# A change to a kernel

A Trainium2 kernel in raw Bass. Each change is traced through the code before it is run; then its result is given, and at the end why.

## The inputs

From the reference program:

~~~python
kernel_name = 'mk_xattn_seq_d1_seqx_r4_994c63'
~~~

The reference program's inputs, by name, type and shape:

~~~text
x: float32 [4, 1024, 256]
ctx_1024: float32 [4, 154, 256]
L0_xattn_W_qkv: float32 [256, 768]
L0_xattn_W_self_out: float32 [256, 256]
L0_xattn_W_q: float32 [256, 256]
L0_xattn_W_kv: float32 [256, 512]
L0_xattn_W_cross_out: float32 [256, 256]
L0_xattn_W1: float32 [256, 1024]
L0_xattn_b1: float32 [1024]
L0_xattn_W2: float32 [1024, 256]
L0_xattn_b2: float32 [256]
L0_xattn_ln1_scale: float32 [256]
L0_xattn_ln1_bias: float32 [256]
L0_xattn_ln2_scale: float32 [256]
L0_xattn_ln2_bias: float32 [256]
L0_xattn_ln3_scale: float32 [256]
L0_xattn_ln3_bias: float32 [256]
~~~

## The kernel

This version passes the check below. Parts that the changes do not touch are left out, as marked.

~~~python
from contextlib import ExitStack
import concourse.bass as bass
from concourse import mybir
ALU = mybir.AluOpType
ACT = mybir.ActivationFunctionType
AX = mybir.AxisListType
F32 = mybir.dt.float32
BF16 = mybir.dt.bfloat16
F32R = mybir.dt.float32r
P = 128
EPS = 1e-6
MASKED = -1e30
LOWEST = -3e38
def decoder_block_kernel(
    nc, x, ctx_in, w_qkv, w_self_out, w_q, w_kv, w_cross_out, w1, b1, w2, b2,
    ln1_s, ln1_b, ln2_s, ln2_b, ln3_s, ln3_b, out,
):
    B, L, D = x.shape
    LX = ctx_in.shape[1]
    F = w1.shape[1]
    H, DK = 16, 16
    SCALE = float(DK) ** -0.5
    KC = D // P
    FC = F // P
    HF = 512
    TT = HF // P
    NV = DK + 1
    KPX = LX // 2
    NPART = 2
    HALF = P // 2
    KROWS = HALF - NPART
    RUNS = {"q": ((0, 0, 2, True), (2, 1, 1, False)), "k": ((0, 0, 2, False), (2, 0, 1, False))}
    def dram(name, shape, dt):
        return nc.dram_tensor(name, shape, dt, kind="Internal").ap()
# ... lines 35 to 43 left out
    def one(ap, i):
        return ap[bass.ds(i, 1)]
    def tokens(ap, b, hf):
        return one(ap, b).rearrange("b (h t p) d -> p (b h) t d", p=P, t=TT)[:, hf]
    with ExitStack() as ctx:
        def sb(name, shape, dt=F32):
            return ctx.enter_context(nc.sbuf_tensor(name, shape, dt))
        def sem(name):
            return ctx.enter_context(nc.semaphore(name))
        bank = ctx.enter_context(nc.psum_tensor("bank", [P, 8, HF], F32))
# ... lines 54 to 58 left out
        with ExitStack() as early:
            def sb_early(name, shape):
                return early.enter_context(nc.sbuf_tensor(name, shape, F32R))
# ... lines 62 to 76 left out
        VCOLS = (L // P) * 8 * NV + 32 - NV
# ... lines 78 to 89 left out
        mx = sb("mx", [P, 2, 2, 32])
        mxc = sb("mxc", [P, 2, 32])
        nm = sb("nm", [32, 2, NPART, P], F32R)
        oT = sb("oT", [P, 2, HF // 32, 32])
        oN = sb("oN", [P, 2, HF // 32, 32])
        oC = sb("oC", [P, 2, HF])
        with ExitStack() as room:
            def sb_room(name, shape, dt=F32):
                return room.enter_context(nc.sbuf_tensor(name, shape, dt))
            NPT = 16
# ... lines 100 to 118 left out
        HRING = 4
# ... lines 120 to 148 left out
        A, C, E = Dense("A", False, 4), Dense("C", True, 4), Dense("E", True, 0)
# ... lines 150 to 163 left out
        class Attention:
            def __init__(self, n, causal, nk, nkb, qp, kp_dram, v_dram, out_dram, s_banks, acc, m_banks,
# ... lines 166 to 173 left out
                for hf in range(2):
                    for kb in range(4 * (hf + 1) if causal else nkb):
                        lo = max(HF * hf, P * kb) if causal else HF * hf
                        self.steps.append((hf, kb, lo, HF * (hf + 1) - lo))
                self.NS = len(self.steps)
# ... lines 179 to 189 left out
                self.M0 = sum(gap < turn_at for gap in units_at)
                self.last = [max(s for s in range(self.NS) if self.steps[s][0] == hf) for hf in range(2)]
                self.diag = [s for s in range(self.NS) if causal and P * self.steps[s][1] >= HF * self.steps[s][0]]
                self.ND = 2 * len(self.diag)
# ... lines 194 to 211 left out
            def tile_use(self, v, n):
                if isinstance(v, int) and v == 0:
                    return n
                return (self.MT + 1) * v + n - (n < self.M0)
            def turn_use(self, v):
                return (self.MT + 1) * (v + 1) - 1 + self.M0 * (v < 4 * B - 1)
        SA = Attention("S", True, L, L // P, q_parts, k_parts, v_aug, self_ctx, [0, 1, 2], [3], [(4, 5), (6, 7)],
# ... lines 219 to 221 left out
        XA = Attention("X", False, LX, 2, qx_parts, kx_parts, vx_aug, cross_ctx, [0, 1, 4], [5], [(2, 3), (6, 7)],
                       units_at=(0, 8, 9, 11, 15, 17), turn_at=4, weigh_at=(1, 0, 3, 2),
                       sums_at=(5, 1), invert_at=(5, 2), back_at=(6, 5), divide_at=(3, 1))
        EARLY_UNITS, EARLY_SLOTS, EARLY_FROM = 1, 12, 20
# ... lines 226 to 229 left out
        EARLY_UNITS_X, EARLY_SLOTS_X, EARLY_FROM_X = 1, 5, 6
# ... lines 231 to 234 left out
        LAG = 2
        TAIL = LAG + 1
        PROBS_STEPS = NPT // 4
        def order_heads(copy, dst, src, c, done):
            for k in range(KC):
                for j in range(2):
                    copy(ordered(dst, k, c, j), heads(src, k, c, j)).then_inc(done, 1)
        def ordered(w, k, c, j):
            return w[:, k, P * c:P * c + P].rearrange("p (g j d a) -> p j g d a", g=2, j=2, d=DK)[:, j]
        def heads(w, k, c, j):
            return w[:, k, P * c:P * c + P].rearrange("p (a j g d) -> p j g d a", g=2, j=2, d=DK)[:, j]
        def keys_of(a, v):
            width = a.nkb * P
            at = 0 if a.causal else width * (v // 4)
            return k_st[v % 4][:, :, at:at + width]
        def unit_banks(a, use, ring):
            x, y = a.m_banks[use % ring]
            return bank[:, x:y + 1, :]
        def fill_stacks(eng, w, filled):
            eng.memset(q_st[w][:, :, :].rearrange("p i t -> p (i t)").bitcast(F32), 0.0).then_inc(filled, 1)
            eng.memset(k_st[w][:, :, :].rearrange("p i t -> p (i t)").bitcast(F32), 1.0).then_inc(filled, 1)
        def sequence(eng, a, slot):
            for q in range(4 * B * a.NS + max(TAIL, a.divide_at[1] + 1)):
                slot(q, 0)
        block = ctx.enter_context(nc.Block())
        @block.sync
        def _(sp):
            def load_x(ph, src, b, hf):
                sp.dma_start(xt[:, hf], tokens(src, b, hf)).then_inc(ph.x_in[hf], 16)
            def load_ctx(b):
                sp.dma_start(cx[:, :, :], one(ctx_in, b).rearrange("b (k p) d -> p (b k) d", p=KPX)).then_inc(cx_in, 16)
# ... lines 266 to 315 left out
            def load_stacks(a, v0, b, sides="qk"):
                w, u = v0 % 4, v0 // 2 + 2 * b
                for side, st, src in (("q", q_st, a.q_dram), ("k", k_st, a.k_dram)):
                    for j in range(2):
                        for r, first, count, repeated in RUNS[side] if side in sides else ():
                            rows = one(src, u).rearrange("u s (g j d a) t -> d (u s) g j (a t)", g=2, j=2, d=DK)[:, :, w % 2, j]
                            rows = (rows[:, first:first + 1].to_broadcast([DK, count, 2 * L]) if repeated
                                    else rows[:, first:first + count])
                            p0 = HALF * j + DK * r
                            sp.dma_start(st[w][p0:p0 + DK * count, :, :].bitcast(F32),
                                         rows.rearrange("d s (i t) -> d s i t", i=2)).then_inc(a.stack_in[w], 16)
            def load_values(a, v0, b):
                c = v0 % 4 // 2
                src = one(a.v_dram, v0 // 4 + b)
                if a.causal:
                    sp.dma_start(v_cur[c][:, 0:a.nkb * 8 * NV].rearrange("p (k e) -> p k e", k=a.nkb),
                                 src.rearrange("b (k p) (c e) -> p (b k) c e", p=P, c=2)[:, :, c]).then_inc(a.v_in[c], 16)
                else:
                    src = src.rearrange("b t (c e) -> t (b c) e", c=2)[:, c]
                    for k, (t0, t1) in enumerate(((0, P), (P, a.nk))):
                        sp.dma_start(v_cur[c][0:t1 - t0, 8 * NV * k:8 * NV * k + 8 * NV], src[t0:t1]).then_inc(a.v_in[c], 16)
            def rows(a, v0, b):
                par = v0 % 2
                sp.wait_ge(a.m_free, a.turn_use(v0) + 4 * b * (a.MT + 1) + 1)
                for j in range(2):
                    for c in range(NPART):
                        row = HALF * j + KROWS + c
                        sp.dma_start(q_st[v0 % 4][row:row + 1, :, :].rearrange("s a (q t) -> s (a q) t", t=P).bitcast(F32),
                                     nm[16 * j:16 * j + 16, par, c, :].bitcast(F32)).then_inc(a.rows_in[par], 16)
            for s in range(4):
                sp.wait_ge(A.parts_stored[s], 16 + 16 * 2)
            def first_stacks(hf):
                if hf == 0:
                    sp.wait_ge(ones_ok, 2)
                    load_stacks(SA, 0, 0)
            def second_stacks(hf):
                if hf == 0:
                    sp.wait_ge(st_filled, 2)
                    load_stacks(SA, 1, 0)
            def third_stacks(hf):
                if hf == 0:
                    rows(SA, 0, 0)
                    sp.wait_ge(st_filled, 4)
                    load_stacks(SA, 2, 0)
                else:
                    load_values(SA, 1, 0)
# ... lines 362 to 371 left out
                def store(v0, b):
                    u = v0 // 2 + 2 * b
                    for hf in range(2):
                        sp.wait_ge(a.oC_ready[hf], 1 + u + 1)
                        sp.dma_start(one(a.out_dram, u).rearrange("u p t -> p (u t)")[:, HF * hf:HF * hf + HF],
                                     oC[:, hf]).then_inc(a.oC_stored[hf], 16)
# ... lines 378 to 408 left out
            def load_dense(ph, src, cdram, b, hf):
                load_x(ph, src, b, hf)
                sp.dma_start(cT[:, hf], cdram[bass.ds(2 * b, 2)].rearrange("c p t -> p c t")[:, :, HF * hf:HF * hf + HF]
                             ).then_inc(ph.x_in[hf], 16)
            def first_c():
                for hf in range(2):
                    load_dense(C, x, self_ctx, 0, hf)
                for dst, src in ((w1_sb, w1), (w2_sb, w2)):
                    sp.dma_start(dst[:, :, :], src.rearrange("(k p) n -> p k n", p=P)).then_inc(w_ffn, 16)
# ... lines 418 to 421 left out
            def sums_c(b, hf, more):
                sp.wait_ge(C.xn_done, 2 + 2 * (2 * b + hf) + 2)
                sp.dma_start(tokens(x1_dram, b, hf), xn[:, hf]).then_inc(x1_stored[hf], 16)
                if more:
                    load_dense(C, x, self_ctx, b + 1, hf)
            def ahead_c():
                for hf in range(2):
                    sums_c(0, hf, True)
                sp.wait_ge(k_spare, 2)
                for v in range(2):
                    load_stacks(XA, v, 0, "k")
# ... lines 433 to 436 left out
            def products_c(b, hf):
                for c in range(2):
                    sp.wait_ge(C.lo_ready, 2 + 2 * (2 * b + hf) + c + 1)
                    sp.dma_start(one(qx_parts, 2 * b + c).rearrange("u s p t -> p (u s) t")[:, :, HF * hf:HF * hf + HF],
                                 parts_c[:, hf, c].bitcast(F32)).then_inc(C.parts_stored[2 * hf + c], 16)
# ... lines 442 to 462 left out
            def load_c(b, hf):
                sp.dma_start(cT[:, hf], cross_ctx[bass.ds(2 * b, 2)].rearrange("c p t -> p c t")[:, :, HF * hf:HF * hf + HF]
                             ).then_inc(c_in[hf], 16)
            def first_e():
                for hf in range(2):
                    load_x(E, x1_dram, 0, hf)
                    load_c(0, hf)
# ... lines 470 to 472 left out
            def store_e(b, left):
                for hf in range(2):
                    n = 2 * b + hf
                    if left > hf:
                        sp.wait_ge(E.xn_done, 2 + 2 * n + 4)
                        load_c(b + 1 + hf, 1 - hf)
                    sp.wait_ge(y_done, 2 + 2 * n + 2)
                    sp.dma_start(tokens(out, b, hf), xn[:, hf]).then_inc(y_stored[hf], 16)
                    if left:
                        load_x(E, x1_dram, b + 1, hf)
# ... lines 483 to 491 left out
        def _(pe):
            def transposes(ph, n, hf, b0):
                pe.wait_ge(ph.nx_ready, n + 1)
                for k in range(KC):
                    for t in range(TT):
                        last = pe.transpose(bank[:, b0 + k, P * t:P * t + P], nx[:, hf, t, P * k:P * k + P], ident[:, :])
                    last.then_inc(ph.tp_ready, 1)
            def project(dst, w, cols, src):
                for k in range(KC):
                    last = pe.matmul(dst, w[:, k, cols], src[:, k, :], start=(k == 0), stop=(k == KC - 1))
                return last
            def product(dst, terms, between=None):
                for j, (a_hi, a_lo, b_hi, b_lo) in enumerate(terms):
                    if between and j:
                        between(j - 1)
                    pe.matmul(dst, a_hi, b_lo, start=(j == 0), stop=False)
                    pe.matmul(dst, a_lo, b_hi, start=False, stop=False)
                    last = pe.matmul(dst, a_hi, b_hi, start=False, stop=(j == len(terms) - 1))
                return last
# ... lines 511 to 532 left out
            def turn(a, v0, b, ring):
                v, par = v0 + 4 * b, v0 % 2
                use, m = a.turn_use(v0) + 4 * b * (a.MT + 1), a.m_banks[a.turn_use(v0) % ring][0]
                if a.causal:
                    pe.wait_ge(a.mxc_ready, v + 1)
                pe.wait_ge(a.m_free, use - (min(a.M0, ring - 1) if v0 < 4 * B - 1 else 0))
                src = mxc[:, par] if a.causal else mx[:, par, 0]
                pe.transpose(bank[0:32, m, 0:P], src, ident[:, :]).then_inc(a.m_ready, 1)
            def first_tiles(a, tiles, ring):
                for v, n in tiles:
                    max_tile(a, v, 0, n, ring)
                    if v == 1 and n == a.M0 - 1:
                        turn(a, 0, 0, ring)
            pe.wait_ge(w_in, 16 * 8)
            pe.wait_ge(consts_ok, 1)
            def values_a(b, hf, i, between):
                pe.wait_ge(v_evac, 2 + 5 * b + 2 * hf + i)
                for t in range(2 * i, 2 * i + 2):
                    last = product(bank[:, 7, D * (t % 2):D * (t % 2) + D],
                                   [(nxT_hi[:, hf, k, P * t:P * t + P], nxT_lo[:, hf, k, P * t:P * t + P], wv_hi[:, k, :],
                                     wv_lo[:, k, :]) for k in range(KC)])
                    if t == 2 * i:
                        between(hf, 6 + 4 * i)
                last.then_inc(v_ready, 1)
                between(hf, 7 + 4 * i)
            def dense_a(b, more, early=None):
                def between(hf, j):
                    if early:
                        first_tiles(SA, early[EARLY_SLOTS * hf + j], EARLY_UNITS)
# ... lines 562 to 609 left out
                def scores(v0, b, s, i):
                    v, w = v0 + 4 * b, v0 % 4
                    hf, kb, lo, n = a.steps[s]
                    m = a.s_banks[(4 * (a.NS * v0 + s) + i) % a.SB]
                    if s == 0 and i == 0:
                        pe.wait_ge(a.rows_in[v0 % 2], 4 * 16 * (v0 // 2 + 2 * b + 1))
                    pe.wait_ge(a.exp_done, 4 * (a.NS * v + s) + i + 1)
                    rows = slice(HALF * (i % 2), HALF * (i % 2) + HALF)
                    pe.matmul(bank[:, m, 0:n], keys_of(a, v0)[rows, i // 2, P * kb:P * kb + P],
                              q_st[w][rows, i // 2, lo:lo + n], start=True, stop=True).then_inc(a.st_ready, 1)
# ... lines 620 to 655 left out
            def project_c(b, hf, i):
                n = 2 * b + hf
                pe.wait_ge(C.x_in[hf], 32 * b + 32)
                pe.wait_ge(C.xn_done, 2 + 2 * n + i - 1)
                for t in range(2 * i, 2 * i + 2):
                    for k in range(KC):
                        last = pe.matmul(bank[:, 4 + i, D * (t % 2):D * (t % 2) + D], cT[:, hf, k, P * t:P * t + P],
                                         wso_sb[:, k, :], start=(k == 0), stop=(k == KC - 1))
                last.then_inc(C.o_ready, 1)
            def ahead_c(step):
                if step == 3:
                    pe.wait_ge(SA.m_free, (SA.MT + 1) * 4 * B)
                    pe.wait_ge(w_late, 16 * 4)
                if step in (3, 7, 11, 15):
                    project_c(0, step // 8, step // 4 % 2)
            attention(SA, ahead_c)
            def dense_c(b, more, early=None):
                def between(hf, j):
                    if early:
                        first_tiles(XA, early[EARLY_SLOTS_X * hf + j], EARLY_UNITS_X)
                for hf in range(2):
                    n = 2 * b + hf
                    transposes(C, n, hf, 6)
                    between(hf, 0)
                    for i in range(2):
                        if more:
                            project_c(b + 1, hf, i)
                        between(hf, 1 + i)
                    pe.wait_ge(C.nxT_ready, 2 * n + 2)
                    for c in range(2):
                        pe.wait_ge(C.lo_ready, 2 + 2 * n + c - 1)
                        project(bank[:, c], wqx_sb, slice(P * c, P * c + P), nxT[:, hf]).then_inc(C.p_ready, 1)
                        between(hf, 3 + c)
# ... lines 689 to 696 left out
            def project_e(b, hf, i, o_bank=4):
                n = 2 * b + hf
                pe.wait_ge(c_lo, n + 1)
                pe.wait_ge(E.xn_done, 2 + 2 * n + i - 1)
                for t in range(2 * i, 2 * i + 2):
                    last = product(bank[:, o_bank + i, D * (t % 2):D * (t % 2) + D],
                                   [(cT_hi[:, hf, k, P * t:P * t + P], cT_lo[:, hf, k, P * t:P * t + P], wco_hi[:, k, :],
                                     wco_lo[:, k, :]) for k in range(KC)])
                last.then_inc(E.o_ready, 1)
            def ahead_e(step):
                if step == 2:
                    pe.wait_ge(XA.m_free, (XA.MT + 1) * 4 * B)
                    pe.wait_ge(w_low, 1)
                if step in (3, 4):
                    project_e(0, 0, step - 3, 2)
                if step == 7:
                    transposes(E, 0, 0, 2)
# ... lines 714 to 749 left out
            def scaled(ph, i, n, hf, b0):
                for k in range(KC):
                    act.wait_ge(ph.tp_ready, 2 * n + k + 1)
                    act.activation(nxT[:, hf, k, :], bank[:, b0 + k, :], ACT.Identity, bias=lnb_sb[:, i, k:k + 1],
                                   scale=lns_sb[:, i, k:k + 1]).then_inc(ph.nxT_ready, 1)
            def high(ph, use, dst, src):
                act.wait_ge(ph.p_ready, use + 1)
                act.copy(dst, src).then_inc(ph.hi_ready, 1)
            def values_a(b, hf, i):
                act.wait_ge(v_ready, 5 * b + 2 * hf + i + 1)
                for t in range(2 * i, 2 * i + 2):
                    last = act.copy(vst[:, hf, t, :, 0:DK],
                                    bank[:, 7, D * (t % 2):D * (t % 2) + D].rearrange("p (h d) -> p h d", d=DK))
                last.then_inc(v_evac, 1)
            def tokens_high(n, hf, k):
                act.wait_ge(A.nxT_ready, KC * n + k + 1)
                act.copy(nxT_hi[:, hf, k, :], nxT[:, hf, k, :]).then_inc(nxT_high_a, 1)
# ... lines 767 to 845 left out
            def context_high(b, hf):
                act.wait_ge(c_in[hf], 16 * b + 16)
                act.copy(cT_hi[:, hf], cT[:, hf]).then_inc(c_hi, 1)
            def ahead_e(step):
                if step == 0:
                    act.wait_ge(XA.st_ready, 4 * XA.NS * (4 * B - 3))
                    context_high(0, 0)
            attention(XA, ahead_e)
            def scaled_e(n, hf):
                scaled(E, 2, n, hf, 2)
                for k in range(KC):
                    act.wait_ge(E.nxT_ready, 2 * n + k + 1)
                    act.copy(nT_hi[:, hf, k, :], nxT[:, hf, k, :]).then_inc(nxT_high, 1)
            def dense_e(b, more):
                for hf in range(2):
                    n = 2 * b + hf
                    for f in range(FC):
                        act.wait_ge(h_ready, FC * n + f + 1)
                        act.wait_ge(h_lo, FC * n + f + 1)
                        act.activation(hT[:, f % HRING, :], bank[:, f % 2, :], ACT.Relu, bias=b1_sb[:, f:f + 1]).then_inc(h_evac, 1)
                        if f == 1 and (hf == 0 or more):
                            context_high(b + hf, 1 - hf)
                    if hf == 0 or more:
                        scaled_e(n + 1, 1 - hf)
            scaled_e(0, 0)
            act.wait_ge(w_high, 2)
            act.copy(w2_hi, w2_sb[:, :, :]).then_inc(w_high, 1)
            for b in range(B - 1):
                dense_e(b, True)
            dense_e(B - 1, False)
        @block.vector
        def _(dve):
            fill_stacks(dve, 0, ones_ok)
            dve.memset(vst[:, :, :, :, DK:NV].rearrange("p a t h e -> p (a t h) e"), 1.0).then_inc(ones_ok, 1)
            dve.memset(vstx[:, :, :, DK:NV].rearrange("p k h e -> p (k h) e"), 1.0).then_inc(ones_ok, 1)
            dve.memset(mx[:, :, :, :].rearrange("p a b c -> p (a b c)"), LOWEST).then_inc(ones_ok, 1)
            dve.memset(nx_mem[:, 2 * VCOLS - 32 + NV:2 * VCOLS], 0.0).then_inc(ones_ok, 1)
            dve.memset(partsx[:, :, :, LX:2 * P].rearrange("p c s t -> p (c s) t").bitcast(F32), 0.0).then_inc(ones_ok, 1)
            for ph, k in ((A, 10), (C, 2)):
                dve.sem_inc(ph.lo_ready, k)
            for ph in (C, E):
                dve.sem_inc(ph.xn_done, 2)
            dve.sem_inc(y_done, 2)
            for a in (SA, XA):
                dve.sem_inc(a.acc_free, 2)
                for hf in range(2):
                    dve.sem_inc(a.oC_ready[hf], 1)
            def moments(ph, src, n, hf):
                for t in range(TT):
                    last = dve.bn_stats(stats[:, hf, t, :], src[:, hf, t, :])
                last.then_inc(ph.stat_done, 1)
                dve.wait_ge(ph.stat_done, n + 1)
                dve.sem_inc(ph.stat_seen, 1)
                for t in range(TT):
                    last = dve.bn_aggr(mv[:, hf, t, :], stats[:, hf, t, :])
                last.then_inc(ph.var_ready, 1)
            def normalize(ph, src, n, hf):
                dve.wait_ge(ph.rstd_ready, n + 1)
                for t in range(TT):
                    last = dve.tensor_scalar(nx[:, hf, t, :], src[:, hf, t, :], mv[:, hf, t, 0:1], rstd[:, hf, t:t + 1],
                                             ALU.subtract, ALU.mult)
                last.then_inc(ph.nx_ready, 1)
            def low(ph, use, part, src):
                dve.wait_ge(ph.hi_ready, use + 1)
                dve.tensor_tensor(part[:, 1, :], src, part[:, 0, :].bitcast(F32), ALU.subtract).then_inc(ph.lo_ready, 1)
            def max_tile(a, v0, b, n, ring):
                v, par = v0 + 4 * b, v0 % 2
                blocks, _, keys, part = a.tiles[n]
                use, banks = a.tile_use(v, n), unit_banks(a, a.tile_use(v0, n), ring)
                dve.wait_ge(a.m_ready, use + 1)
                dve.tensor_reduce(mx[:, par, part].rearrange("p (j y) -> p j y", j=2)[:, :, blocks.start:blocks[-1] + 1:blocks.step],
                                  banks[:, :, 0:len(blocks) * keys].rearrange("p j (y k) -> p j y k", k=keys), AX.X, ALU.max
                                  ).then_inc(a.m_free, 1)
                if a.causal and n == a.MT - 1:
                    dve.wait_ge(a.m_free, use + 1)
                    dve.tensor_tensor(mxc[:, par], mx[:, par, 0], mx[:, par, 1], ALU.max).then_inc(a.mxc_ready, 1)
            def negate(a, v0, b, ring):
                v, par = v0 + 4 * b, v0 % 2
                use, m = a.turn_use(v0) + 4 * b * (a.MT + 1), a.m_banks[a.turn_use(v0) % ring][0]
                if v0 >= 2:
                    dve.wait_ge(a.rows_in[par], 4 * 16 * (v0 // 2 + 2 * b))
                dve.wait_ge(a.m_ready, use + 1)
                dve.tensor_scalar(nm[:, par, 0, :], bank[0:32, m, 0:P], -1.0, None, ALU.mult).then_inc(a.nm_hi, 1)
                dve.wait_ge(a.nm_hi, v + 1)
                dve.scalar_tensor_tensor(nm[:, par, 1, :], bank[0:32, m, 0:P], -1.0, nm[:, par, 0, :].bitcast(F32),
                                         ALU.mult, ALU.subtract).then_inc(a.m_free, 1)
            def first_tiles(a, tiles, ring):
                for v, n in tiles:
                    max_tile(a, v, 0, n, ring)
                    if v == 1 and n == a.M0 - 1:
                        negate(a, 0, 0, ring)
            def moments_a(b, hf):
                dve.wait_ge(A.x_in[hf], 16 * b + 16)
                moments(A, xt, 2 * b + hf, hf)
            def tokens_low(n, hf, k):
                dve.wait_ge(nxT_high_a, KC * n + k + 1)
                dve.tensor_tensor(nxT_lo[:, hf, k, :], nxT[:, hf, k, :], nxT_hi[:, hf, k, :].bitcast(F32),
                                  ALU.subtract).then_inc(nxT_low_a, 1)
            def dense_a(b, more, early=None):
                def between(hf, j):
                    if early:
                        first_tiles(SA, early[EARLY_SLOTS * hf + j], EARLY_UNITS)
                for hf in range(2):
                    n = 2 * b + hf
                    if more:
                        moments_a(b + 1, hf)
                    for s in range(4):
                        for j in range(2):
                            between(hf, (2 * s if s < 3 else 8) + j)
                        low(A, 10 * b + 4 * hf + s, parts[:, s], bank[:, 2 + s % 2, :])
                        if s == 1 and more:
                            normalize(A, xt, n + 2, hf)
                        if s == 2:
                            for j in range(2):
                                between(hf, 6 + j)
                    if hf == 0:
                        dve.wait_ge(cxT_high, b + 1)
                        dve.tensor_tensor(cxT_lo[:, :, :], cxT[:, :, :], cxT_hi[:, :, :].bitcast(F32), ALU.subtract).then_inc(cxT_low, 1)
                    for j in range(2):
                        between(hf, 10 + j)
                for c in range(2):
                    low(A, 10 * b + 8 + c, partsx[:, c, :, 0:LX], bank[:, 2 + c, 0:LX])
            moments_a(0, 0)
            normalize(A, xt, 0, 0)
            moments_a(0, 1)
            normalize(A, xt, 1, 1)
            for k in range(KC):
                tokens_low(0, 0, k)
            for b in range(B - 3):
                dense_a(b, True)
            for i in range(3):
                dense_a(B - 3 + i, i < 2, early_slots[2 * EARLY_SLOTS * i:2 * EARLY_SLOTS * (i + 1)])
            def attention(a, ahead):
                def turn_sums(v0, b, hf):
                    v = v0 + 4 * b
                    dve.wait_ge(a.oN_done, 2 + 2 * v + hf - 1)
                    dve.wait_ge(a.pv_done, PROBS_STEPS + a.NS * v + a.last[hf] + 1)
                    dve.transpose(oT[:, hf].rearrange("p c d -> p (c d)"), bank[:, a.acc[hf % a.AB], :]).then_inc(a.acc_free, 1)
                def invert(v0, b, hf):
                    n = 2 * (v0 + 4 * b) + hf
                    dve.wait_ge(a.acc_free, 2 + n + 1)
                    dve.reciprocal(rs[:, hf, :], oT[:, hf, :, DK]).then_inc(a.rs_done, 1)
                def turn_back(v0, b, hf):
                    v, u = v0 + 4 * b, v0 // 2 + 2 * b
                    dve.wait_ge(a.oN_done, 2 + 2 * v + hf + 1)
                    dve.wait_ge(a.oC_stored[hf], 16 * u + 16)
                    dve.transpose(oC[:, hf, :], oN[:, hf].rearrange("p c d -> p (c d)")).then_inc(a.oC_ready[hf], 1)
                def window(v0):
                    for n in range(a.MT + 1):
                        if n == a.M0:
                            negate(a, v0 + 1, 0, a.MB)
                        for hf in range(2):
                            v1 = v0 - hf
                            if n == a.sums_at[hf] and v1 >= 0:
                                turn_sums(v1, 0, hf)
                        for hf in range(2):
                            v1 = v0 - hf
                            if n == a.invert_at[hf] and v1 >= 0:
                                invert(v1, 0, hf)
                        for hf in range(2):
                            v1 = v0 - hf
                            if n == a.back_at[hf] and v1 >= 0 and v1 % 2:
                                turn_back(v1, 0, hf)
                        if n < a.MT:
                            max_tile(a, v0 + 2, 0, n, a.MB)
                def slot(q):
                    v0, s = q // a.NS, q % a.NS
                    if v0 + 1 < 4 * B and s == a.turn_at // 5:
                        negate(a, v0 + 1, 0, a.MB)
                    for hf in range(2):
                        v1, s1 = divmod(q - LAG, a.NS)
                        if 4 * B - 2 - hf <= v1 < 4 * B and s1 == a.last[hf]:
                            turn_sums(v1, 0, hf)
                            invert(v1, 0, hf)
                        v1, s1 = divmod(q - TAIL, a.NS)
                        if 4 * B - 2 - hf <= v1 and v1 % 2 and s1 == a.last[hf]:
                            turn_back(v1, 0, hf)
                    ahead(q - (4 * B - 2) * a.NS)
                for v0 in range(4 * B - 2):
                    window(v0)
                for q in range((4 * B - 2) * a.NS, 4 * B * a.NS + TAIL):
                    slot(q)
            def weights_split(w, hi, lo, n):
                dve.tensor_copy(hi[:, :, :], w[:, :, :]).then_inc(w_high, 1)
                dve.wait_ge(w_high, n)
                dve.tensor_tensor(lo[:, :, :], w[:, :, :], hi[:, :, :].bitcast(F32), ALU.subtract).then_inc(w_low, 1)
            def residual(ph, b, hf, o_bank, per):
                n = 2 * b + hf
                dve.wait_ge(ph.x_in[hf], per * b + per)
                for i in range(2):
                    dve.wait_ge(ph.o_ready, 2 * n + i + 1)
                    dve.tensor_tensor(xn[:, hf, 2 * i:2 * i + 2, :], xt[:, hf, 2 * i:2 * i + 2, :],
                                      bank[:, o_bank + i, :].rearrange("p (t d) -> p t d", t=2), ALU.add).then_inc(ph.xn_done, 1)
                dve.wait_ge(ph.xn_done, 2 + 2 * n + 2)
                moments(ph, xn, n, hf)
            def sums_c(b, hf):
                dve.wait_ge(x1_stored[hf], 16 * b + 16)
                residual(C, b, hf, 4, 32)
            def ahead_c(step):
                if step in (9, 17):
                    sums_c(0, step // 16)
                if step == 15:
                    dve.wait_ge(SA.pv_done, PROBS_STEPS + (4 * B - 2) * SA.NS)
                    normalize(C, xn, 0, 0)
            attention(SA, ahead_c)
            def dense_c(b, more, early=None):
                def between(hf, j):
                    if early:
                        first_tiles(XA, early[EARLY_SLOTS_X * hf + j], EARLY_UNITS_X)
                for hf in range(2):
                    n = 2 * b + hf
                    between(hf, 0)
                    if hf == 0 or more:
                        normalize(C, xn, n + 1, 1 - hf)
                    between(hf, 1)
                    if more:
                        sums_c(b + 1, hf)
                    between(hf, 2)
                    for c in range(2):
                        low(C, 2 * n + c, parts_c[:, hf, c], bank[:, c, :])
                        between(hf, 3 + c)
            dve.wait_ge(SA.pv_done, PROBS_STEPS + 4 * B * SA.NS)
            for b in range(B - 2):
                dense_c(b, True)
            dense_c(B - 2, True, early_slots_x[:2 * EARLY_SLOTS_X])
            dense_c(B - 1, False, early_slots_x[2 * EARLY_SLOTS_X:])
            weights_split(wco_sb, wco_hi, wco_lo, 1)
            def context_low(n, hf):
                dve.wait_ge(c_hi, n + 1)
                dve.tensor_tensor(cT_lo[:, hf], cT[:, hf], cT_hi[:, hf].bitcast(F32), ALU.subtract).then_inc(c_lo, 1)
            def scaled_low(n, hf):
                for k in range(KC):
                    dve.wait_ge(nxT_high, 2 * n + k + 1)
                    dve.tensor_tensor(nT_lo[:, hf, k, :], nxT[:, hf, k, :], nT_hi[:, hf, k, :].bitcast(F32),
                                      ALU.subtract).then_inc(nxT_low, 1)
            def sums_e(b, hf, o_bank=4):
                dve.wait_ge(y_stored[hf], 16 * b + 16)
                residual(E, b, hf, o_bank, 16)
            def ahead_e(step):
                if step == 1:
                    dve.wait_ge(w_ffn, 16 * 2)
                    dve.wait_ge(XA.st_ready, 4 * XA.NS * (4 * B - 2))
                    weights_split(w1_sb, w1_hi, w1_lo, 2)
                if step == 2:
                    context_low(0, 0)
                if step == 4:
                    sums_e(0, 0, 2)
                if step == 6:
                    dve.wait_ge(XA.pv_done, PROBS_STEPS + (4 * B - 2) * XA.NS)
                    normalize(E, xn, 0, 0)
                if step == 2 * XA.NS:
                    scaled_low(0, 0)
            attention(XA, ahead_e)
            def dense_e(b, more):
                for hf in range(2):
                    n = 2 * b + hf
                    for f in range(FC):
                        dve.wait_ge(h_evac, 2 + FC * n + f + 1)
                        dve.tensor_copy(hT_hi[:, f, :], hT[:, f % HRING, :]).then_inc(h_hi, 1)
                        if f == 2 and (hf == 0 or more):
                            context_low(n + 1, 1 - hf)
                    if hf == 0 or more:
                        sums_e(b + hf, 1 - hf)
                        normalize(E, xn, n + 1, 1 - hf)
                        scaled_low(n + 1, 1 - hf)
                    dve.wait_ge(xb_ready, n + 1)
                    for i in range(2):
                        dve.wait_ge(f_ready, 2 * n + i + 1)
                        dve.tensor_tensor(xn[:, hf, 2 * i:2 * i + 2, :], xt[:, hf, 2 * i:2 * i + 2, :],
                                          bank[:, 6 + i, :].rearrange("p (t d) -> p t d", t=2), ALU.add).then_inc(y_done, 1)
            dve.wait_ge(w_high, 3)
            dve.tensor_tensor(w2_lo, w2_sb[:, :, :], w2_hi.bitcast(F32), ALU.subtract).then_inc(w_low, 1)
            dve.wait_ge(XA.pv_done, PROBS_STEPS + 4 * B * XA.NS)
            for b in range(B - 1):
                dense_e(b, True)
            dense_e(B - 1, False)
        @block.gpsimd
        def _(pool):
            pool.memset(ident[:, :], 0.0).then_inc(pool_const, 1)
            pool.memset(minus_half[:, :], -0.5).then_inc(pool_const, 1)
            pool.memset(eps_sb[:, :], EPS).then_inc(pool_const, 1)
            pool.memset(eye[:, :], 0.0).then_inc(pool_const, 1)
            pool.memset(below[:, :], 0.0).then_inc(pool_const, 1)
            pool.wait_ge(pool_const, 5)
            pool.affine_select(out=ident[:, :], in_=ident[:, :], compare_op=ALU.not_equal, fill=1.0, base=0,
                               pattern=[[1, P]], channel_multiplier=-1).then_inc(consts_ok, 1)
            for j in range(2):
                pool.affine_select(out=eye[:, HALF:P], in_=eye[:, HALF:P], compare_op=ALU.not_equal, fill=1.0, base=HALF * j,
                                   pattern=[[1, HALF]], channel_multiplier=-1).then_inc(eyes_ok, 1)
                pool.wait_ge(eyes_ok, j + 1)
            for j in range(2):
                rows = below[HALF * j:HALF * j + HALF, :]
                pool.affine_select(out=rows, in_=rows, compare_op=ALU.is_ge, fill=MASKED, base=0,
                                   pattern=[[-1, P]], channel_multiplier=1).then_inc(eyes_ok, 1)
                pool.wait_ge(eyes_ok, 3 + j)
            fill_stacks(pool, 1, st_filled)
            def deviation(ph, n, hf):
                pool.wait_ge(ph.var_ready, n + 1)
                pool.tensor_tensor(veps[:, hf, :], mv[:, hf, :, 1], eps_sb[:, :], ALU.add).then_inc(ph.eps_done, 1)
                pool.wait_ge(ph.eps_done, n + 1)
                pool.tensor_tensor(rstd[:, hf, :], veps[:, hf, :], minus_half[:, :], ALU.pow).then_inc(ph.rstd_ready, 1)
            def tokens_low(n, hf, k):
                pool.wait_ge(nxT_high_a, KC * n + k + 1)
                pool.tensor_tensor(nxT_lo[:, hf, k, :], nxT[:, hf, k, :], nxT_hi[:, hf, k, :].bitcast(F32),
                                   ALU.subtract).then_inc(nxT_low_a, 1)
            def dense_a(b, more):
                for hf in range(2):
                    if more:
                        deviation(A, 2 * (b + 1) + hf, hf)
                    for k in range(KC):
                        if hf == 0 or more:
                            tokens_low(2 * b + hf + 1, 1 - hf, k)
            def weights_low(lo, raw, hi, use):
                pool.wait_ge(w_high_a, use + 1)
                pool.tensor_tensor(lo, raw, hi.bitcast(F32), ALU.subtract).then_inc(w_low_a, 1)
            def heads_low(lo, raw, hi, c, use):
                for k in range(KC):
                    for j in range(2):
                        weights_low(ordered(lo, k, c, j), heads(raw, k, c, j), ordered(hi, k, c, j), use + 2 * k + j)
            for c in range(4):
                heads_low(wqk_lo, wqkv_sb, wqk_hi, c, 2 * KC * c)
                if c in (1, 3):
                    deviation(A, c // 2, c // 2)
            for k in range(KC):
                weights_low(wv_lo[:, k, :], wqkv_sb[:, k, 2 * D:3 * D], wv_hi[:, k, :], 2 * KC * 4 + k)
            for c in range(2):
                heads_low(wkx_lo, wkv_sb, wkx_hi, c, KC * (9 + 2 * c))
            for k in range(KC):
                weights_low(wvx_lo[:, k, :], wkv_sb[:, k, D:2 * D], wvx_hi[:, k, :], KC * 13 + k)
            pool.wait_ge(w_low_a, KC * 14)
            fill_stacks(pool, 2, st_filled)
            pool.wait_ge(nxT_low_a, KC)
            for b in range(B - 1):
                dense_a(b, True)
            dense_a(B - 1, False)
            pool.wait_ge(A.lo_ready, 10 + 10 * B)
            pool.wait_ge(v_evac, 2 + 5 * B)
            fill_stacks(pool, 3, st_filled)
            for a in (SA, XA):
                pool.sem_inc(a.oN_done, 2)
            def attention(a, ahead):
                def mask(v0, b, s):
                    for p in range(2):
                        use = 4 * (a.NS * v0 + s) + 2 * p
                        pool.wait_ge(a.exp_done, a.SB + use + 2 + 4 * b * 4 * a.NS)
                        pool.sem_inc(a.exp_seen, 1)
                        tri = probs[:, use % NPT:use % NPT + 2, 0:P]
                        pool.affine_select(out=tri, in_=tri, compare_op=ALU.is_ge, fill=0.0, base=0,
                                           pattern=[[0, 2], [1, P]], channel_multiplier=-1).then_inc(a.mask_done, 1)
                def divide(v0, b, hf):
                    v, g, u = v0 + 4 * b, v0 % 2, v0 // 2 + 2 * b
                    if not g:
                        pool.wait_ge(a.oC_ready[hf], 1 + u)
                    pool.wait_ge(a.rs_done, 2 * v + hf + 1)
                    pool.tensor_tensor(oN[:, hf, :, DK * g:DK * g + DK], oT[:, hf, :, 0:DK],
                                       rs[:, hf, :].unsqueeze(2).to_broadcast([P, 16, DK]), ALU.mult).then_inc(a.oN_done, 1)
                def slot(q, b):
                    v0, s = q // a.NS, q % a.NS
                    for hf in range(2):
                        v1 = v0 - hf
                        if s == a.divide_at[hf] and 0 <= v1 < 4 * B:
                            divide(v1, b, hf)
                    if v0 < 4 * B and s in a.diag:
                        mask(v0, b, s)
                    if v0 >= 4 * B - 2:
                        ahead(q - (4 * B - 2) * a.NS)
                sequence(pool, a, slot)
            def spare_keys(w):
                pool.wait_ge(SA.st_ready, 4 * SA.NS * (4 * B - 3 + w))
                spare = k_st[w][:, :, :].rearrange("p i t -> p (i t)").rearrange("p (x t) -> p x t", t=2 * P)[:, :, LX:2 * P]
                pool.memset(spare.bitcast(F32), 0.0).then_inc(k_spare, 1)
            def ahead_c(step):
                if step in (2, 6):
                    pool.wait_ge(w_late, 16 * 4)
                    order_heads(pool.tensor_copy, wqx_sb, wq_sb, step // 4, w_ordered)
                if step in (7, 8, 15):
                    spare_keys({7: 0, 8: 1, 15: 2}[step])
                if step in (11, 19):
                    deviation(C, step // 16, step // 16)
            attention(SA, ahead_c)
            spare_keys(3)
            def dense_c(b, more):
                for hf in range(2):
                    n = 2 * b + hf
                    if more:
                        deviation(C, n + 2, hf)
            for b in range(B - 1):
                dense_c(b, True)
            dense_c(B - 1, False)
            pool.wait_ge(C.tp_ready, KC * 2 * B)
            for c in range(2):
                pool.memset(v_cur[c][:, 8 * NV:2 * 8 * NV], 0.0).then_inc(v_spare, 1)
            def biased_e(n, hf):
                deviation(E, n, hf)
                pool.wait_ge(E.xn_done, 2 + 2 * n + 2)
                pool.tensor_tensor(xt[:, hf], xn[:, hf], b2_sb[:, :].unsqueeze(1).to_broadcast([P, TT, D]),
                                   ALU.add).then_inc(xb_ready, 1)
            def ahead_e(step):
                if step == 4:
                    biased_e(0, 0)
            attention(XA, ahead_e)
            def dense_e(b, more):
                for hf in range(2):
                    n = 2 * b + hf
                    for f in range(FC):
                        pool.wait_ge(h_hi, FC * n + f + 1)
                        pool.tensor_tensor(hT_lo[:, f, :], hT[:, f % HRING, :], hT_hi[:, f, :].bitcast(F32), ALU.subtract).then_inc(h_lo, 1)
                    if hf == 0 or more:
                        biased_e(n + 1, 1 - hf)
            pool.sem_inc(h_lo, HRING)
            for b in range(B - 1):
                dense_e(b, True)
            dense_e(B - 1, False)
_PRE = "L0_xattn_"
_INS = ["x", "ctx_1024"] + [_PRE + n for n in (
    "W_qkv", "W_self_out", "W_q", "W_kv", "W_cross_out", "W1", "b1", "W2", "b2",
    "ln1_scale", "ln1_bias", "ln2_scale", "ln2_bias", "ln3_scale", "ln3_bias")]
def kernel(**inputs):
    import numpy as _np
    import concourse.bacc as _bacc
    from concourse import mybir as _mybir
    from concourse.bass_utils import run_bass_kernel_spmd as _run
    nc = _bacc.Bacc("TRN2", target_bir_lowering=False, num_devices=1)
    arrays, args = {}, []
    for name in _INS:
        a = _np.ascontiguousarray(inputs[name])
        arrays[f"in_{name}_dram"] = a
        args.append(nc.dram_tensor(f"in_{name}_dram", a.shape, _mybir.dt.from_np(a.dtype), kind="ExternalInput").ap())
    shape = arrays["in_x_dram"].shape
    args.append(nc.dram_tensor("out_0_dram", shape, _mybir.dt.float32, kind="ExternalOutput").ap())
# ... lines 1276 to 1279 left out
~~~

## The check

Each version is built for the chip and then run in the instruction-level simulator with its race detector on. The run must end, and the outputs must be finite and agree with the reference within bounds. A version can fail by a data race, a semaphore race, a deadlock, NaN or inf, wrong values, a read of memory that it has not written, or a refusal by the build. The simulator fills memory that was never written with NaN and refuses most reads of bytes that still belong to an earlier tile.

## Change 1, to the kernel above

~~~diff
--- before.py
+++ after.py
@@ -1069,6 +1069,7 @@
                 dense_c(b, True)
             dense_c(B - 2, True, early_slots_x[:2 * EARLY_SLOTS_X])
             dense_c(B - 1, False, early_slots_x[2 * EARLY_SLOTS_X:])
+            dve.tensor_tensor_reduce(oT[:, 0].rearrange("p c d -> p (c d)"), bank[:, 0, :], oT[:, 1].rearrange("p c d -> p (c d)"), 1.0, -3e38, ALU.add, ALU.max, mxc[:, 0, 0:1])
             weights_split(wco_sb, wco_hi, wco_lo, 1)
             def context_low(n, hf):
                 dve.wait_ge(c_hi, n + 1)
~~~

### Trace

1. The diff has one hunk. On the Vector queue, between the last `dense_c` call and `weights_split(wco_sb, ...)`, it adds one `tensor_tensor_reduce`. It writes `oT[:, 0]` (flat, 16*32 = 512 columns) and `mxc[:, 0, 0:1]`, and it reads PSUM `bank[:, 0, :]` (512 fp32, one whole bank) and `oT[:, 1]` (512). It has no wait of its own and no increment.

2. Are the operands legal? All three streams are [128, 512] F32. Only one input is in PSUM, so the limit of one PSUM tensor input holds. Everything starts at partition 0, and no DMA or Pool access to PSUM is added. The printed lines give no ground for a refusal; the Trainium skill does not say how the builder treats this particular call.

3. Has bank 0 been written? `project(bank[:, c], wqx_sb, ...)` with c = 0 fills all 512 columns. The DVE reads them in `low(C, 2 * n + c, parts_c[:, hf, c], bank[:, c, :])` behind `hi_ready`, which follows `p_ready`. The last use is n = 2B-1, c = 0, so the data is present and the earlier PE write is ordered before the new read.

4. Is `oT` still being read by Pool? `divide` reads `oT[:, hf]` and increments `oN_done`. For the last self-attention unit v = 4B-1, an odd number, `turn_back` waits `oN_done >= 2 + 2*v + hf + 1` for hf 0 and 1. Both divides have ended before the new write. The DVE transposes into `oT` were waited for in `invert` through `acc_free`. Later, cross-attention `turn_sums` overwrites all of `oT[:, hf]` before anything uses it, so the values survive.

5. Is `mxc[:, 0]` still needed? Its PE reader is `turn` for causal SA only, since XA takes `mx[:, par, 0]`. The SA `negate` waits for `m_ready` from the last such turn. That write is dead and harmless.

6. Who touches bank 0 next? XA is built with `s_banks` `[0, 1, 4]`, so `a.s_banks[(4 * (a.NS * v0 + s) + i) % a.SB]` at v0 = 0, s = 0, i = 0 gives index 0, bank 0. The first XA score matmul writes `bank[:, 0, 0:n]`, with n = 512.

7. Does something hold that matmul behind the new read? It waits for `rows_in[0] >= 4 * 16 * 1 = 64` and `exp_done >= 1`. The rows come from `nm` of unit 0. Its `negate(a, 0, 0, ring)` runs inside `first_tiles` when v == 1 and n == M0-1, which is within `dense_c` and ahead of the new instruction. The SP `rows` wait therefore passes without it.

8. The other wait is `exp_done >= 1`. Mask waits `a.SB + use + 2`, which shows SB = 3 counts given in advance. The line giving them is left out, as is the start of the PE `attention`. Could it depend on the new instruction? The new instruction increments nothing. A release would have to come from a later DVE increment: `w_high` or `w_low` of `weights_split`, or `m_free` from XA's window(0). The printed PE wait on `w_low` sits in `ahead_e` at step 2, near the end of XA, far too late. The latest DVE signal tied to bank 0 is `C.lo_ready`, raised by the last `low`, before the new read.

9. A middle trip, s = 0, i = 3, gives index 3 % 3 = 0, bank 0 again, after one exp by ACT. The ACT read of bank 0 thus also lacks order with the DVE read. In the last windows, DVE `m_free` and `pv_done` chains order everything, but the first uses come much earlier.

10. Does queue order rescue it? PE and DVE are separate queues. The bank was released by `lo_ready`, and the extra read comes after that release. The Trainium skill's PSUM page says two engines on one bank and quadrant at the same time collide, and that the hardware does not arbitrate.

11. What about the neighbours? `weights_split` touches only `wco_*`, disjoint from the new operands. The added instruction consumes no semaphore, so no count shifts and no deadlock follows.

12. Weighing: outputs would likely stay right, because the written bytes are dead. The unordered pair is the DVE read of bank 0 against the first XA score matmul into bank 0. The left-out prologue could close it only through a later DVE signal, and none printed fits. The forecast is a data race on PSUM bank 0.

Verdict before the run: it fails with a data race (chance of passing: 8 in 100).

### Result

The version failed with a data race.

~~~text
PsumBankConflict: PSUM bank conflict (core 0): PE WRITE(bank) and the earlier DVE READ(bank) both use PSUM bank 0, partitions 0-31, and nothing orders them: the earlier instruction is DVE instruction #740 and engine PE is only synchronized with DVE instructions through #739.
Prior Instruction I-14023 : DVE TENSOR_TENSOR_REDUCE_ADD_MAX out=[dt.float32@oT_set:[[1024, 128], [1, 512]], dt.float32@mxc_set:[[64, 128], [1, 1]]] in=[dt.float32@bank_set:[[4096, 128], [1, 512]], dt.float32@oT_set+512:[[1024, 128], [1, 512]], -300000000000000000000000000000000000000, 1] isa_opcode=174 verify=True op_name=TENSOR_TENSOR_REDUCE_ADD_MAX rd1_en=True subdim=0 shape=CustomDveShape.TTSS imm2=0.0 row=1 perf_max=0 stateful=False 
Current Instruction I-6591 :  PE Matmult wait:S[X_exp_done]>=1 out=[dt.float32@bank_set:[[4096, 128], [1, 512]]] in=[dt.float32r@q_st0_set:[[2048, 64], [1, 512]], dt.float32r@k_st0_set:[[2048, 64], [1, 128]]] start_tensor_calc=True stop_tensor_calc=True tile_size=(64, 128) tile_position=(0, 0)  update:S[X_st_ready]++1
~~~

## Trying a fix

Step 12, resting on steps 6 to 9, found this fault. Prior instruction I-14023, DVE #740, is the added read of `bank[:, 0, :]`; current instruction I-6591 is the first XA score matmul. Its `X_exp_done >= 1` leaves PE synchronized only through #739.

~~~diff
--- before.py
+++ after.py
@@ -614,4 +614,6 @@
                     if s == 0 and i == 0:
                         pe.wait_ge(a.rows_in[v0 % 2], 4 * 16 * (v0 // 2 + 2 * b + 1))
+                        if a is XA and v0 == 0:
+                            pe.wait_ge(C.lo_ready, 2 + 4 * B + 1)
                     pe.wait_ge(a.exp_done, 4 * (a.NS * v + s) + i + 1)
                     rows = slice(HALF * (i % 2), HALF * (i % 2) + HALF)
@@ -1070,5 +1072,5 @@
             dense_c(B - 2, True, early_slots_x[:2 * EARLY_SLOTS_X])
             dense_c(B - 1, False, early_slots_x[2 * EARLY_SLOTS_X:])
-            dve.tensor_tensor_reduce(oT[:, 0].rearrange("p c d -> p (c d)"), bank[:, 0, :], oT[:, 1].rearrange("p c d -> p (c d)"), 1.0, -3e38, ALU.add, ALU.max, mxc[:, 0, 0:1])
+            dve.tensor_tensor_reduce(oT[:, 0].rearrange("p c d -> p (c d)"), bank[:, 0, :], oT[:, 1].rearrange("p c d -> p (c d)"), 1.0, -3e38, ALU.add, ALU.max, mxc[:, 0, 0:1]).then_inc(C.lo_ready, 1)
             weights_split(wco_sb, wco_hi, wco_lo, 1)
             def context_low(n, hf):
~~~

`C.lo_ready` starts at 2 and gains 4 * B from `low`, so count 4 * B + 3 needs the added read. The first XA score then follows it. Earlier printed waits need at most 4 * B + 2, and the extra increment comes after those counted. The DVE reaches it without any XA score, so a deadlock is unlikely. Left-out waits and the increment on this instruction form are the remaining risks. Chance of passing: 88 in 100.

The patched version passed the check.

The run confirms that the new count orders the added read before the first XA score; the patched version was not run on a chip. The patch cures the fault and keeps the whole change. It gives up overlap of the reduction with that score and the PE work queued behind it. Both hunks passed together, and neither was tested alone.

## Why change 1 failed

The PSUM page of the Trainium skill gives the deciding rule: two engines on the same bank and quadrant at once raise a collision, and the hardware does not arbitrate. Before the change, the DVE's last printed read of bank 0 was in `low`, and the order that PE already had on the DVE covered it.

If the two accesses overlap on a chip, the run ends with an error status and the read mostly returns wrong data. Here the read's results appear dead in the printed lines, so the consequence that they support is the error status. Not run on a chip.

The trace in hindsight. The forecast was right. Steps 6 and 8 decided it, and both hold. Step 8 rested on left-out lines for who grants the first `exp_done` counts, and step 9 on the unseen ACT read; the result settles the first doubt and is silent on the second. Step 2 left the builder's acceptance open; the call was built as `TENSOR_TENSOR_REDUCE_ADD_MAX`. Steps 4 and 5 fit the pass of the patched version, which keeps the same writes to `oT` and `mxc`.

To carry over. When a read of a PSUM bank is added after the phase that used the bank, find the next access by another engine, read or write, to that bank and a quadrant that the read touches, and check that its waits depend, directly or through other waits, on an increment of the reading engine that is attached to the new read or to a later compute instruction, or that is issued at or behind an explicit drain that follows the read.
